# A change to a kernel

A Trainium2 kernel in raw Bass. Each change is traced through the code before it is run; then its result is given, and at the end why.

## The inputs

The reference program's inputs, by name, type and shape:

~~~text
x: float32 [4, 256, 128]
ctx_1024: float32 [4, 1601, 128]
mask_Bx1xSxS2_if1: int32 [4, 1, 256, 1601]
L0_xattn_Wqkv: float32 [384, 128]
L0_xattn_Wout: float32 [128, 128]
L0_xattn_b_out: float32 [128]
L0_xattn_Wgate: float32 [128, 128]
L0_xattn_b_gate: float32 [128]
L0_xattn_gamma: float32 [128]
L0_xattn_beta: float32 [128]
L0_ffn_weight: float32 [128, 128]
L0_ffn_aux_weight1: float32 [128, 128]
L0_ffn_aux_weight2: float32 [128, 128]
L0_ffn_bias: float32 [128]
L1_xattn_wq: float32 [128, 128]
L1_xattn_bq: float32 [128]
L1_xattn_wk: float32 [128, 128]
L1_xattn_bk: float32 [128]
L1_xattn_wv: float32 [128, 128]
L1_xattn_bv: float32 [128]
L1_xattn_wo: float32 [128, 128]
L1_xattn_bo: float32 [128]
L1_ffn_gate_W: float32 [128, 8]
L1_ffn_gate_b: float32 [8]
L1_ffn_expert_W: float32 [8, 128, 128]
L1_ffn_expert_b: float32 [8, 128]
~~~

## The kernel

This version passes the check below. Parts that the changes do not touch are left out, as marked.

~~~python
from contextlib import ExitStack, contextmanager
import concourse.bass as bass
from concourse import mybir
import numpy as np
NB, SQ, SK, D = 4, 256, 1601, 128
H, HD = 16, 8
E = 8
NT = NB * SQ
TS = 124
KT = (SK + TS - 1) // TS
LAST = SK - TS * (KT - 1)
ROWS = SK // KT
SKP = TS * KT
HG = 4
NG = H // HG
BASIS, WIN = 128, 12
TERMS = [(0, 0), (0, 1), (1, 0), (1, 1), (0, 2), (2, 0)]
BIAS_TERMS = [(0, 0), (0, 1), (1, 0), (1, 1), (2, 0)]
BIAS_ROWS = WIN * len(BIAS_TERMS)
HALF, H8 = 64, H // 2
# ... lines 21 to 23 left out
RUNS = [(t, min(t + 2, 13)) for t in range(0, 13, 2)]
NEAR = 42
# ... lines 26 to 42 left out
def stage(nc, G, carried=()):
    used = list(carried)
    def sem(name):
        used.append(nc.alloc_semaphore(name=f"{name}_again"))
        return used[-1]
    G["sem"] = sem
# ... lines 49 to 51 left out
CHUNKS = [(0, 1), (1, 5), (5, 9), (9, KT)]
# ... lines 53 to 69 left out
KEY_OFFSETS = (0, 3, 5)
# ... lines 71 to 77 left out
    for at, (b, n) in first.items():
# ... lines 79 to 89 left out
FOLD_AT = ((1, 7), (1, 8), (1, 9))
WIDE_FROM = NB - 1
VALUES_AT = {NB - 1: (2, 0, 3, 3, 0, 3, 3, 0, 3, 1, 3, 0, 3, 1, 3, 3, 3, 1, 3, 1, 3, 2, 2, 2, 2, 2),
# ... lines 93 to 99 stand in the diff
    first = sum(sum(LOOKS[i]) for i in LOOKS if i < j)
    ahead, after = LOOKS.get(j, (0, 0))
# ... lines 102 to 106 left out
    return steps.index(slot) if slot in steps else None
# ... lines 108 to 112 left out
def main_path(nc, G):
    ps, checks = G["ps"], G["checks"]
    kst, qst, ident, ones_mean = G["k_side"], G["q_side"], G["ident"], G["ones_mean"]
    UB, NJ = KT * NG, 2 * NB
    with ExitStack() as ctx:
        def sb(name, shape, dt=F32):
            return ctx.enter_context(nc.sbuf_tensor(name, shape, dt))
        sems = []
        def sem(name):
            sems.append(nc.alloc_semaphore(name=name))
# ... lines 123 to 135 stand in the diff
        zeros = sb("zeros", [128, 128], BF16)
# ... lines 137 to 143 stand in the diff
        x, xn, att = sb("x", [128, NT]), sb("xn", [128, NT]), sb("att", [128, NT])
# ... lines 145 to 167 left out
        beta_cols = G["beta_cols"]
        XT = 2 * NB
# ... lines 170 to 176 stand in the diff
        rs, rs_t, rs_row = sb("rstd", [128, 2, KT]), sb("rstd_turned", [KT, TS]), sb("rstd_rows", [128, KT])
# ... lines 178 to 199 left out
        tok_in, ct_in = ([sem(f"{a}_in{n}") for n in range(NC)] for a in ("tok", "ct"))
        table_in = [sem(f"table_in{n}") for n in range(NC)]
        bias_in = [sem(f"bias_in{n}") for n in range(3)]
        k_in = [sem(f"k_in{n}") for n in range(NC)]
        far_k_in, far_q_in = ([sem(f"far_{a}_in{n}") for n in range(4)] for a in "kq")
# ... lines 205 to 212 left out
        (scores_ready, probs_ready, probs_used, sums_copied, mask_seen, zeroed, den_ready, den_below, den_inside, batch_done,
         all_inside, checked) = (sem(n) for n in (
            "scores_ready", "probs_ready", "probs_used", "sums_copied", "mask_seen", "zeroed", "den_ready", "den_below", "den_inside",
            "batch_done", "all_inside", "checked"))
        (resid, post_aggr, post_var, post_normed, ffn_done, post_pow, o_diff, gated, q1_full, q1_hi, q1_rest, q1_mid, q1_lo, bz_summed,
         folds, gate_exp, gate_step, expert_sum) = (sem(n) for n in (
# ... lines 219 to 224 stand in the diff
            "prs_halved", "comb_ready", "comb_r_ready"))
        y_done = [sem(f"y_done{t}") for t in range(TT)]
        least_ready, lowest_ready = sem("least_ready"), sem("lowest_ready")
# ... lines 228 to 236 left out
        def rows_of(t):
            return LAST if t == KT - 1 else TS
        def columns(b):
            return slice(b * SQ, (b + 1) * SQ)
        def query_slot(j, run=0):
            return 2 * (j % 2) + (run % 2 if j < NB else 0)
        def far_queries(j, run=0):
# ... lines 244 to 262 left out
        def tensor_program(pe):
# ... lines 264 to 323 left out
            def keys(b, n, k):
                (t0, t1), (k_0, k_1) = CHUNKS[n], CHUNK_KEYS[n]
                w = k_1 - k_0
                if k == 0:
                    pe.wait_ge(cn_ready, NC * b + n + 1)
                    fill(LOW, "k0", b, n)
                    pe.matmul(ps[:, LOW, 0:w], w0c[:, 2, :], cn[:, k_0:k_1], start=True, stop=True).then_inc(made[LOW], 1)
                    fill(HIGH, "k1", b, n)
                    if b == 0 and n == 0:
                        pe.wait_ge(wk1_in, 16)
                    pe.matmul(ps[:, HIGH, 0:w], wk1[:], ct[:, k_0:k_1], start=True, stop=True).then_inc(made[HIGH], 1)
                else:
                    bank, tiles = (HIGH, LOW)[k - 1], range(t0 + 2 * (k - 1), min(t0 + 2 * k, t1))
                    fill(bank, "v", b, n)
                    for i, t in enumerate(tiles):
                        r = rows_of(t)
                        last = pe.matmul(ps[0:r, bank, 2 * D * i:2 * D * i + 2 * D], ct[:, TS * t:TS * t + r],
                                         wvv.rearrange("p l d -> p (l d)"), start=True, stop=True)
                    last.then_inc(made[bank], 1)
            def sample(j, c):
# ... lines 344 to 357 left out
                for h in range(H8):
                    for half, bank in enumerate((2 * c, 2 * c + 1) if j == 0 else (LOW, HIGH)):
                        rows = slice(HALF * half, HALF * half + SAMPLE_ROWS)
# ... lines 361 to 364 left out
            def turn_maxima(j):
# ... lines 366 to 373 left out
# ... lines 374 to 394 stand in the diff
                        pe.wait_ge(shift2_in, 32 * (j + 1))
                banks = (2 * (u % 2), 2 * (u % 2) + 1)
                for i in range(2):
                    for half, bank in enumerate(banks):
# ... lines 399 to 417 stand in the diff
# ... lines 418 to 542 left out
            def beside(j, slot):
                if j and slot == (3 if j < WIDE_FROM else 2):
                    pick(j - 1)
                if (j, slot) in TURN_RSTD_AT:
                    turn_rstd(TURN_RSTD_AT[j, slot])
                if (j, slot) in SPREAD_X_AT:
                    spread_queries(SPREAD_X_AT.index((j, slot)))
                if (j, slot) in QUERIES_AT:
                    other_queries(QUERIES_AT.index((j, slot)))
                if (j, slot) in CENTRE_X_AT:
                    centre_x(CENTRE_X_AT.index((j, slot)))
                if (j, slot) in FOLD_AT:
                    fold_weights(FOLD_AT.index((j, slot)))
                if keys_at(j, slot) is not None:
                    keys(*keys_at(j, slot))
                if j + 1 < NJ and slot in sample_at(j):
                    k = sample_at(j).index(slot)
                    if k < 2:
                        sample(j + 1, k)
                    else:
                        turn_maxima(j + 1)
                if gate_at(j, slot) is not None:
                    gate(j - 1, gate_at(j, slot))
                if (j, slot) in CENTRE_EXPERTS_AT:
                    centre_experts(CENTRE_EXPERTS_AT.index((j, slot)))
                if expert_at(j, slot) is not None:
                    experts(j - 5, expert_at(j, slot))
# ... lines 570 to 604 left out
            for u in range(0, NJ * UB, 2):
                j, pair = u // UB, u % UB // 2
# ... lines 607 to 616 stand in the diff
# ... lines 617 to 635 left out
        def sync_program(sp):
# ... lines 637 to 714 left out
            def store_output(b):
                if b:
                    sp.wait_ge(out_sem, 16 * TT * b)
                for t in range(TT):
                    sp.wait_ge(seen[LOW], side.of(LOW, "expert", b, t))
                    at = b * SQ + 128 * t
                    sp.dma_start(G["out"][at:at + 128], y[:, b % 2, t, :]).then_inc(out_sem, 16)
            def load_tables(n):
                k_0, k_1 = CHUNK_KEYS[n]
# ... lines 724 to 731 stand in the diff
# ... lines 732 to 982 left out
        def scalar_program(act):
            def exp(u):
                rows = rows_of(u % UB // NG)
                act.wait_ge(scores_ready, u + 1)
                if taken_ahead(u):
                    act.wait_ge(probs_used, taken_ahead(u))
                s = 2 * (u % 2)
                act.activation(probs_of(u)[0:rows, :], ps[0:rows, s:s + 2, :].rearrange("p a n -> p (a n)"), ACT.Exp)\
                   .then_inc(probs_ready, 1)
# ... lines 992 to 1044 left out
            def load_turned(b):
                bank, n = last_values(NC - 1)
                act.wait_ge(made[bank], side.of(bank, "v", b - 1, n))
                for n, (k_0, k_1) in ((0, (0, CHUNK_KEYS[1][1])), (2, (CHUNK_KEYS[2][0], SK))):
                    act.dma_start(ct[:, k_0:k_1], G["ctx_t"][b, :, k_0:k_1]).then_inc(ct_in[n], 16)
            def load_bulk(j, i):
# ... lines 1051 to 1054 left out
                elif (j, i) == (0, 3):
# ... lines 1056 to 1063 stand in the diff
                    load_turned(1)
# ... lines 1065 to 1072 left out
                elif (j, i) == (1, 15):
# ... lines 1074 to 1080 stand in the diff
            act.wait_ge(made[LOW], side.of(LOW, "weights"))
# ... lines 1082 to 1084 left out
            act.dma_start(tok[:, CHUNKS[2][0]:KT, :].rearrange("p t d -> p (t d)"), G["ctx_first"][:, D * CHUNKS[2][0]:]).then_inc(tok_in[2], 16)
            act.dma_start(ct[:, CHUNK_KEYS[2][0]:SK], G["ctx_t"][0, :, CHUNK_KEYS[2][0]:SK]).then_inc(ct_in[2], 16)
# ... lines 1087 to 1136 left out
            act.wait_ge(last_added, 1)
# ... lines 1138 to 1145 stand in the diff
                    dve.bn_stats(xst[:, t, :], xtok[:, t, :]).then_inc(x_stats, 1)
                dve.wait_ge(x_stats, t1)
                for t in range(t0, t1):
                    dve.bn_aggr(xmv[:, t, :], xst[:, t, :]).then_inc(x_aggr, 1)
                dve.wait_ge(x_aggr, t1)
                dve.tensor_scalar(rab[:, t0:t1, 0], xmv[:, t0:t1, 1], EPS, None, ALU.add).then_inc(x_var, 1)
                dve.tensor_scalar(rab[:, t0:t1, 1], xmv[:, t0:t1, 1], 1.0 + EPS, EPS * EPS, ALU.mult, ALU.add).then_inc(x_var, 1)
            def turn_first_queries():
                dve.wait_ge(spread, 1)
# ... lines 1155 to 1169 stand in the diff
                dve.tensor_tensor(q[:, cols], q[:, cols], q2[:, cols], ALU.add).then_inc(q_full, 1)
            def norm_queries(k):
                cols = slice(SQ, SQ + 512) if k == 0 else slice(SQ + 512, NT)
# ... lines 1173 to 1177 left out
            def turn_queries(k):
                three = lambda a: a.rearrange("p (b n) -> p b n", n=SQ)
                cols = slice(SQ, SQ + 512) if k == 0 else slice(SQ + 512, NT)
                width = cols.stop - cols.start
                low, high = (ps[:, LOW, :], ps[:, HIGH, :]) if k == 0 else (ps[:, LOW, 0:SQ], ps[:, LOW, SQ:2 * SQ])
                for bank in (LOW, HIGH)[0:2 - k]:
# ... lines 1184 to 1190 stand in the diff
                for bank in (LOW, HIGH)[0:2 - k]:
                    dve.sem_inc(seen[bank], 1)
                dve.tensor_tensor(q[:, cols], q[:, cols], q2[:, cols], ALU.add).then_inc(q_full, 1)
# ... lines 1194 to 1208 left out
            def token_stats(n):
                t0, t1 = CHUNKS[n]
                dve.wait_ge(tok_in[min(n, 2)], 16)
                for t in range(t0, t1):
                    r = rows_of(t)
                    dve.bn_stats(stats[0:r, t, :], tok[0:r, t, :]).then_inc(bn_done, 1)
                dve.wait_ge(bn_done, t1)
                for t in range(t0, t1):
                    r = rows_of(t)
                    dve.bn_aggr(mv[0:r, t, :], stats[0:r, t, :]).then_inc(aggr_done, 1)
# ... lines 1219 to 1229 stand in the diff
                    dve.bn_aggr(mv[0:r, t, :], stats[0:r, t, :]).then_inc(aggr_done, 1)
                dve.wait_ge(aggr_done, KT * (b + 1))
                if b > 1:
                    dve.wait_ge(r_out, 16 * (b - 1))
                dve.tensor_scalar(rs_row[:], mv[:, :, 1], EPS, None, ALU.add).then_inc(var_done, 1)
            def norm_context(n):
# ... lines 1236 to 1239 left out
                dve.tensor_tensor(cn[:, k_0:k_1], ct[:, k_0:k_1], ps[:, bank, 0:k_1 - k_0], ALU.mult).then_inc(cn_ready, 1)
            def copy_turned_rstd(b):
# ... lines 1242 to 1248 stand in the diff
                dve.wait_ge(table_in[n], 16)
                if c >= 2:
                    dve.wait_ge(lo0, max(c - 1, 2))
                dve.wait_ge(made[LOW], side.of(LOW, "k0", b, n))
                dve.scalar_tensor_tensor(out=ka[:, s, 0:w], in0=ps[:, LOW, 0:w], scalar=beta_cols[:, 2:3], in1=k_table[:, 2 * k_0:2 * k_0 + w],
                                         op0=ALU.add, op1=ALU.mult)
# ... lines 1255 to 1260 stand in the diff
                last.then_inc(seen[LOW], 1)
            def high_part(b, n):
                c, s = NC * b + n, n % 2
                w = CHUNK_KEYS[n][1] - CHUNK_KEYS[n][0]
                b2, n2 = chunk_before(b, n, 2)
                dve.wait_ge(k_in[n2], QL * (b2 + 1))
                dve.wait_ge(k0_out[s], 16 * (c // 2))
                dve.wait_ge(k0_full, c + 1)
                dve.tensor_copy(kp0[:, s, 0, 0:w], ka[:, s, 0:w]).then_inc(hi0, 1)
            def middle_part(b, n):
                c, s = NC * b + n, n % 2
                w = CHUNK_KEYS[n][1] - CHUNK_KEYS[n][0]
                dve.wait_ge(rest0, c + 1)
                dve.tensor_copy(kp0[:, s, 1, 0:w], ka[:, s, 0:w]).then_inc(mid0, 1)
            def both_values(b, n, k):
# ... lines 1276 to 1293 left out
                for p0, p1 in pieces:
                    r, nt = rows_of(p1 - 1), p1 - p0
                    at = 2 * D * (p0 - a0)
                    both = ps[0:r, bank, at:at + 2 * D * nt].rearrange("p (t l h d) -> p t l h d", l=2, h=H, d=HD)
                    dve.tensor_tensor(v[0:r, b % 2, p0:p1, :, 0:HD], both[:, :, 0],
# ... lines 1299 to 1312 stand in the diff
                dve.wait_ge(mask_in, 16 * (i + 1))
                at = 2 * NB + i
                dve.tensor_reduce(checks[:, at:at + 1], mask_q[:, 0:k_1 - k_0], AX.X, ALU.min, apply_absolute_value=True)\
# ... lines 1316 to 1330 left out
# ... lines 1331 to 1342 stand in the diff
                dve.tensor_copy(den[:], ps[:, HIGH, 0:SQ]).then_inc(seen[HIGH], 1)
# ... lines 1344 to 1360 left out
            def fold_weights(k):
# ... lines 1362 to 1373 left out
                else:
                    dve.wait_ge(made[LOW], side.of(LOW, "centred"))
                    dve.tensor_copy(w_123[:], ps[:, LOW, 0:128])
# ... lines 1377 to 1384 stand in the diff
                last.then_inc(seen[LOW], 1)
                dve.wait_ge(seen[LOW], side.of(LOW, "tokens", n))
                for t in range(TT):
                    last = dve.bn_aggr(pmv[:, t, :], pst[:, t, :])
                last.then_inc(post_aggr, 1)
                dve.wait_ge(post_aggr, n + 1)
# ... lines 1391 to 1396 stand in the diff
                dve.wait_ge(made[LOW], side.of(LOW, "spread", n))
                dve.tensor_tensor(ph[:], pg[:], ps[:, LOW, 0:SQ], ALU.mult).then_inc(seen[LOW], 1)
                dve.wait_ge(seen[LOW], side.of(LOW, "spread", n))
# ... lines 1400 to 1405 stand in the diff
# ... lines 1406 to 1410 left out
# ... lines 1411 to 1420 stand in the diff
# ... lines 1421 to 1639 left out
            deviations(*CHUNKS[3])
# ... lines 1641 to 1721 stand in the diff
# ... lines 1722 to 1724 left out
                if looks:
# ... lines 1726 to 1732 stand in the diff
# ... lines 1733 to 1758 left out
def load_keys(eng, G, layer, b, slot, done, terms=range(len(TERMS))):
# ... lines 1760 to 1762 left out
def layer_norm_x(nc, G, tag, src, dst):
    ps, ones_mean = G["ps"], G["ones_mean"]
    HALF, PER = NT // 2, NT // 256
# ... lines 1766 to 1768 left out
        sems = [G["sem"](f"{n}_{tag}") for n in
                ("ln_mean", "ln_centred", "ln_squared", "ln_var", "ln_dev", "ln_rstd", "ln_spread", "ln_normed")]
        mean, centred, squared, var, dev, rstd_ready, spread, normed = sems
        block = ctx.enter_context(nc.Block())
        def half(n):
            return slice(HALF * n, HALF * (n + 1))
# ... lines 1775 to 1815 left out
        loaded, filled = G["sem"]("reloaded"), G["sem"]("refilled")
# ... lines 1817 to 1839 left out
    ps = G["ps"]
# ... lines 1841 to 1843 left out
        q_ready, q_full, hi, rest, mid, lo, stored = (G["sem"](n) for n in (
            "q_ready_redo", "q_full_redo", "q_hi_redo", "q_rest_redo", "q_mid_redo", "q_lo_redo", "q_stored_redo"))
        block = ctx.enter_context(nc.Block())
        def half(n):
            return slice(NT // 2 * n, NT // 2 * (n + 1))
# ... lines 1849 to 1876 left out
def attention_full_maximum(nc, G, layer, att):
    ps = G["ps"]
    bias = layer == 0
    with ExitStack() as ctx:
        def sb(name, shape, dt=F32):
            return ctx.enter_context(nc.sbuf_tensor(f"{name}_redo{layer}", shape, dt))
        def sem(name):
            return G["sem"](f"{name}_redo_{layer}")
        kst, qst = G["k_side"], G["q_side"]
        p = sb("probs", [128, NG, HG * SQ])
        v = sb("values", [128, KT, H, VC])
        vfix = sb("v_tile", [128, 2, H, 32])
        zeros = sb("zeros", [128, 128], BF16)
# ... lines 1890 to 1893 left out
        num = sb("num", [128, SQ])
# ... lines 1895 to 1968 left out
            def exp(n, g, rows=TS):
                act.wait_ge(scores_ready, n + 1 + NG)
                act.wait_ge(probs_used, n + 1)
                s = g % 2
                act.activation(p[0:rows, g, :], ps[0:rows, 2 * s:2 * s + 2, :].rearrange("p a n -> p (a n)"),
                               ACT.Exp).then_inc(probs_ready, 1)
# ... lines 1975 to 2170 left out
    ps = G["ps"]
# ... lines 2172 to 2177 left out
            G["sem"](n) for n in
# ... lines 2179 to 2204 left out
                dve.tensor_scalar(ah[n], ah[n], G["beta_cols"][:, 4:5], None, ALU.add).then_inc(v_full, 1)
# ... lines 2206 to 2219 left out
    ps = G["ps"]
# ... lines 2221 to 2223 left out
        prod, hidden0, hidden1, tanh_done = (G["sem"](n) for n in ("prod", "hidden0", "hidden1", "tanh"))
# ... lines 2225 to 2252 left out
    ps = G["ps"]
    with ExitStack() as ctx:
        L = G["later"]
        v_full, prod = (G["sem"](n) for n in ("v_full", "o1_ps"))
# ... lines 2257 to 2271 left out
def experts(nc, G, x, xn, ew):
    ps = G["ps"]
    TT = NT // 128
    with ExitStack() as ctx:
        def sb(name, shape, dt=F32):
            return ctx.enter_context(nc.sbuf_tensor(f"{name}_again", shape, dt))
        def sem(name):
            return G["sem"](name)
# ... lines 2280 to 2295 left out
        fours, twos, ones = sem("fours"), sem("twos"), sem("ones")
# ... lines 2297 to 2340 left out
        def _(dve):
# ... lines 2342 to 2392 left out
            for t in range(TT):
# ... lines 2394 to 2402 left out
                dve.wait_ge(ones, t + 1)
                dve.wait_ge(base_ready, t + 1)
                dve.tensor_tensor(y[:, t, :], w[:, 0, :], w[:, E, :], ALU.add).then_inc(done, 1)
def all_again(nc, G):
    with ExitStack() as ctx:
        def sb(name, shape, dt=F32):
# ... lines 2409 to 2415 stand in the diff
        ew = sb("expert_w", [128, E * D])
        col = {n: columns[:, i:i + 1] for i, n in enumerate(COLUMNS)}
        G["later"] = {"wout": square["wout"][:], "wgate": square["wgate"][:], "wq": square["L1_wq"][:], "w_ffn": ffn,
                      "wo": square["L1_wo"][:], **col}
        G["last"] = {"gate_w": gw, "gate_b": gb, "expert_b": eb, "lower_index": lower}
# ... lines 2421 to 2427 stand in the diff
        run(layer_norm_x, "a", x, xn)
        run(attention_full_maximum, 0, att)
        run(gate_output, x, xn, att)
# ... lines 2431 to 2438 left out
def program(nc, G):
    with ExitStack() as ctx:
        def sb(name, shape, dt=F32):
            return ctx.enter_context(nc.sbuf_tensor(name, shape, dt))
        G["ps"] = ctx.enter_context(nc.psum_tensor("ps", [128, 8, 512], F32))
# ... lines 2444 to 2450 stand in the diff
        G["ident"] = G["centre_ident"][:, 1, :]
        G["beta_cols"] = sb("beta_products", [128, 5])
# ... lines 2453 to 2470 left out
def first_near(run):
    first = int((TS * RUNS[run][0] + 0.5) * BASIS / SK - 0.5)
    return min(2 * first + 1, SQ - NEAR) if run else 0
def shape_constants():
    def bf16(a):
        bits = a.astype(np.float32).view(np.uint32)
        near = (bits + 0x7FFF + (bits >> 16 & 1)) >> 16
# ... lines 2478 to 2483 left out
        at = (np.arange(n) + 0.5) * BASIS / n - 0.5
# ... lines 2485 to 2489 left out
    gq = (resize(SQ) @ base).T / (2 * SK)
    rk = np.rint(resize(SK) * (2 * SK))
    gp = parts(gq)
    rp = bf16((rk // 16 * 16).astype(np.float32))[0], bf16((rk % 16).astype(np.float32))[0]
    bias_q = np.zeros((2, HALF, KT, SQ), np.uint16)
    bias_k = np.zeros((2, HALF, SKP), np.uint16)
    for t in range(KT):
# ... lines 2497 to 2500 left out
        for n, (a, b) in enumerate(BIAS_TERMS):
            rows = slice(n * WIN, (n + 1) * WIN)
            bias_q[0, rows, t] = gp[a][w0:w0 + WIN]
# ... lines 2504 to 2510 stand in the diff
            out.append(bf16(rest.astype(np.float32))[0])
            rest = rest - (out[-1].astype(np.uint32) << 16).view(np.float32)
        return out
    hq, hk = resize(SQ), resize(SK)
    far_k, far_q = np.zeros((2, 2 * HD, SKP), np.uint16), np.zeros((len(RUNS) + 1, 2, 2 * HD, SQ), np.uint16)
    far_k[1, HD - 1::HD] = 0x3F80
    for run, (t0, t1) in enumerate(RUNS):
# ... lines 2518 to 2520 left out
        n0 = first_near(run)
# ... lines 2522 to 2554 left out
    half = HD // 2
# ... lines 2556 to 2565 left out
    lower = (np.arange(E)[None, :] < np.arange(E)[:, None]).astype(np.float32)
    return {
# ... lines 2568 to 2574 stand in the diff
def lay_out(v):
# ... lines 2576 to 2580 left out
    rows = np.concatenate([ctx, np.zeros((NB, 128 * KT - SK, D), ctx.dtype)], 1)
# ... lines 2582 to 2602 left out
def kernel(**inputs):
# ... lines 2604 to 2607 left out
# ... lines 2608 to 2614 stand in the diff
# ... lines 2615 to 2620 left out
~~~

## The check

Each version is built for the chip and then run in the instruction-level simulator with its race detector on. The run must end, and the outputs must be finite and agree with the reference within bounds. A version can fail by a data race, a semaphore race, a deadlock, NaN or inf, wrong values, a read of memory that it has not written, or a refusal by the build. The simulator fills memory that was never written with NaN and refuses most reads of bytes that still belong to an earlier tile.

## Change 1, to the kernel above

~~~diff
--- before.py
+++ after.py
@@ -93,7 +93,8 @@
              NB: (2, 0, 3, 3, 0, 3, 3, 0, 3, 1, 3, 0, 3, 1, 3, 2, 3, 2, 3, 2, 2, 0, 3, 1, 3, 3)}
 def values_at(j, pair):
     if j < WIDE_FROM:
-        return 2
+        last = 2 * NG * KT // 4 - 1
+        return (1 if j == 0 else 0) if pair == 0 else (3 if j == 0 else 4) if pair == last else 2
     return VALUES_AT.get(j, (2, 0, 3, 3, 1, 0, 3, 3, 3, 2, 2, 1, 3, 1, 3, 1, 3, 0, 3, 1, 3, 1, 3, 1, 3, 3))[pair]
 LOOKS = {1: (0, 1), 2: (0, 1), NB - 1: (1, 2), NB: (1, 3), NB + 1: (1, 3), NB + 2: (1, 2)}
 def looks_of(j):
@@ -123,13 +124,13 @@
             return sems[-1]
         def weights(name, *shape):
             return sb(f"{name}_sb", list(shape) or [128, 128])
-        near = sb("bias_near", [128, KT, NEAR], BF16)
-        p = sb("probs", [128, 4, HG * SQ])
+        near = sb("near_factor", [128, KT, NEAR])
+        p, p_fifth = sb("probs", [128, 4, HG * SQ]), sb("probs_fifth", [128, HG * SQ])
         def prob_slot(u):
-            return u % 4 if u < WIDE_FROM * UB else (u - WIDE_FROM * UB) % 7
+            return u % 4 if u < UB else (u - UB) % 5 if u < WIDE_FROM * UB else (u - WIDE_FROM * UB) % 8
         def probs_of(u):
             slot = prob_slot(u)
-            return p[:, slot, :] if slot < 4 else (ct[:], cn[:], tok[:].rearrange("p t d -> p (t d)"))[slot - 4][:, 0:HG * SQ]
+            return p[:, slot, :] if slot < 4 else (p_fifth[:], ct[:], cn[:], tok[:].rearrange("p t d -> p (t d)"))[slot - 4][:, 0:HG * SQ]
         def taken_ahead(u):
             return max((w + 1 for w in range(max(u - 8, 0), u) if prob_slot(w) == prob_slot(u)), default=0)
         v = sb("values", [128, 2, KT, H, VC])
@@ -137,7 +138,7 @@
         mx = sb("sample_max", [128, 2, H])
         shift = sb("shift", [H, SQ], BF16)
         oacc = sb("out_sums", [128, 2 * 512])
-        num, den, inside = sb("num", [128, SQ]), sb("den", [128, SQ]), sb("inside", [128, SQ], BF16)
+        num, den, inside = p_fifth[:, 2 * SQ:3 * SQ], sb("den", [128, SQ]), sb("inside", [128, SQ], BF16)
         inv = sb("inverse", [128, SQ])
         least, half_prs = sb("least", [128, 1]), sb("half_post_rstd", [128, 2])
         lowest = sb("lowest", [1, 1])
@@ -170,7 +171,7 @@
         xtok, q, q2 = oacc[:].rearrange("p (t d) -> p t d", d=D), att, post
         xst, xmv = sb("x_stats", [128, XT, 6]), sb("x_mean_var", [128, XT, 2])
         rab = sb("x_rstd", [128, XT, 2])
-        q_table = sb("q_table_sb", [128, 2, SQ])
+        q_table = p_fifth[:, 0:2 * SQ].rearrange("p (i n) -> p i n", n=SQ)
         q_cos, q_sin = q_table[:, 0, :], q_table[:, 1, :]
         tok, ct, cn = sb("ctx_tokens", [128, KT, D]), sb("ctx_turned", [128, SK]), sb("ctx_normed", [128, SK])
         stats, mv = sb("row_stats", [128, KT, 6]), sb("mean_var", [128, KT, 2])
@@ -219,6 +220,7 @@
             "residual", "post_aggr", "post_var", "post_normed", "ffn_done", "post_pow", "o_diff", "gated", "q1_full", "q1_hi", "q1_rest",
             "q1_mid", "q1_lo", "bz_summed", "folds", "gate_exp", "gate_step", "expert_sum"))
         first_made, first_seen = sem("first_sample"), sem("first_maxima")
+        near_weighed = sem("near_weighed")
         (e_stats, e_aggr, e_var, gw_centred, last_made, last_scaled, last_sum, last_added, last_step, rank_step, prs_halved, comb_ready,
          comb_r_ready) = (sem(n) for n in (
             "e_stats", "e_aggr", "e_var", "gate_w_centred", "last_made", "last_scaled", "last_sum", "last_added", "last_step", "rank_step",
@@ -374,21 +376,19 @@
                 last.then_inc(made[LOW], 1)
             def scores(u):
                 j, t, g = u // UB, u % UB // NG, u % NG
-                bias, n = j < NB, [t0 for t0, _ in CHUNKS].index(t) if t in [t0 for t0, _ in CHUNKS] else None
+                far, n = j < NB, [t0 for t0, _ in CHUNKS].index(t) if t in [t0 for t0, _ in CHUNKS] else None
                 width = rows_of(t)
                 at = slice(TS * t, TS * t + width)
                 if u >= 2:
                     pe.wait_ge(probs_ready, u - 1)
                 if u % UB == 0:
                     pe.wait_ge(shift_in, 32 * (j + 1))
-                if bias and n and g == 0:
+                if far and n and g == 0:
                     pe.wait_ge(k_in[n], QL * (j + 1))
                 run = t // 2
-                if u < UB and g == 0 and t in (0, 1, 5):
-                    pe.wait_ge(bias_in[(0, 1, 5).index(t)], 32)
-                    if t:
-                        pe.wait_ge(far_k_in[(0, 1, 5).index(t)], 32)
-                if bias and g == 0 and t % 2 == 0 and t:
+                if u < UB and g == 0 and t in (1, 5):
+                    pe.wait_ge(far_k_in[(1, 5).index(t) + 1], 32)
+                if far and g == 0 and t % 2 == 0 and t:
                     pe.wait_ge(far_q_in[query_slot(j, run)], far_queries(j, run))
                     if run == 1:
                         pe.wait_ge(q2_in, QL * (j + 1))
@@ -399,19 +399,16 @@
                         rows = slice(HALF * half, HALF * half + HALF)
                         last = pe.matmul(ps[0:width, bank, SQ * i:SQ * (i + 1)], kst[rows, j % 2, 2 * g + i, at],
                                          qst[rows, query_slot(j, run), 2 * g + i, :], start=i == 0, stop=True, skip_group_check=True)
-                if bias:
-                    for half, bank in enumerate(banks):
-                        rows = slice(HALF * half, HALF * half + HALF)
-                        last = pe.matmul(ps[0:width, bank, :].rearrange("p (i n) -> p i n", n=SQ)[:, :, first_near(run):first_near(run) + NEAR],
-                                         G["bias_w"][rows, at], near[rows, t:t + 1, :].broadcast_to((HALF, 2, NEAR)),
-                                         start=False, stop=True, skip_group_check=True)
                 last.then_inc(scores_ready, 1)
             def values(u):
                 j, t, g = u // UB, u % UB // NG, u % NG
                 rows = rows_of(t)
                 if u in (0, 2):
                     pe.wait_ge(cn_ready, 3 + u // 2)
-                pe.wait_ge(probs_ready, u + 1)
+                if j < NB:
+                    pe.wait_ge(near_weighed, u + 1)
+                else:
+                    pe.wait_ge(probs_ready, u + 1)
                 if j < NB and g == 0 and t in [t0 for t0, _ in CHUNKS]:
                     bank, n = last_values([t0 for t0, _ in CHUNKS].index(t))
                     pe.wait_ge(seen[bank], side.of(bank, "v", j, n))
@@ -607,10 +604,13 @@
                 for w in (u + 2, u + 3):
                     if w < NJ * UB:
                         scores(w)
-                beside(j, 2 * pair)
+                if j >= WIDE_FROM:
+                    beside(j, 2 * pair)
                 for i in range(values_at(j, pair)):
                     values(taken)
                     taken += 1
+                if j < WIDE_FROM:
+                    beside(j, 2 * pair)
                 beside(j, 2 * pair + 1)
             keep_busy(3)
             pick(NJ - 1)
@@ -724,8 +724,7 @@
                 sp.dma_start(k_table[:, 2 * k_0:2 * k_1], G["k_table"][:, 2 * k_0:2 * k_1]).then_inc(table_in[n], 16)
             def load_bias(n):
                 t0, t1 = ((0, 1), (1, 5))[n]
-                sp.dma_start(G["bias_w"][:, TS * t0:TS * t1], G["bias_k"][:, TS * t0:TS * t1]).then_inc(bias_in[n], 16)
-                sp.dma_start(near[:, t0:t1, :], G["near_q"][:, t0:t1, :]).then_inc(bias_in[n], 16)
+                sp.dma_start(near[:, t0:t1, :], G["near_factor"][:, t0:t1, :]).then_inc(bias_in[n], 16)
             load_tokens(0)
             load_turned_chunk(0)
             sp.dma_start(xtok[:, 0:2, :], G["x_tok"][:, 0:2, :]).then_inc(xtok_in, 16)
@@ -1056,8 +1055,7 @@
                     act.dma_start(x[:, SQ:NT], G["x_t"][:, SQ:NT]).then_inc(xrest_in, 16)
                 elif (j, i) == (0, 4):
                     place_far_keys(act, 0, 2)
-                    act.dma_start(G["bias_w"][:, TS * 5:SKP], G["bias_k"][:, TS * 5:SKP]).then_inc(bias_in[2], 16)
-                    act.dma_start(near[:, 5:KT, :], G["near_q"][:, 5:KT, :]).then_inc(bias_in[2], 16)
+                    act.dma_start(near[:, 5:KT, :], G["near_factor"][:, 5:KT, :]).then_inc(bias_in[2], 16)
                 elif (j, i) == (0, 6):
                     load_token_rows(1)
                 elif (j, i) == (0, 16):
@@ -1074,7 +1072,7 @@
                     load_token_rows(3)
             act.dma_start(w0_gb, G["w0_gb"]).then_inc(w0_in, 16)
             act.dma_start(G["centre_ident"][:], G["centre_ident_in"]).then_inc(ident_in, 16)
-            act.dma_start(q_table[:], G["q_table"]).then_inc(q_tab_in, 16)
+            act.dma_start(q_table, G["q_table"]).then_inc(q_tab_in, 16)
             act.dma_start(wvg_columns[:], G["wvg_columns"]).then_inc(beta_in, 16)
             act.dma_start(w0c[:, 4:6, :], G["wv_wk"]).then_inc(wk1_in, 16)
             act.preload_act_table(ACT.Exp)
@@ -1138,8 +1136,20 @@
             act.activation(y[:, (NB - 1) % 2, TT - 1, :], ps[:, ACC, 0:D], ACT.Copy).then_inc(y_done[TT - 1], 1)
             redo_of["ACT"] = read_redo(act)
         def vector_program(dve):
-            def half(n):
-                return slice(512 * n, 512 * n + 512)
+            weighed = 0
+            def weigh_near(j, i):
+                nonlocal weighed
+                while weighed < UB * j + i:
+                    b, t, g = weighed // UB, weighed % UB // NG, weighed % NG
+                    n0, rows = first_near(t // 2), rows_of(t)
+                    if b == 0 and g == 0 and t in (0, 1, 5):
+                        dve.wait_ge(bias_in[(0, 1, 5).index(t)], 16)
+                    at = probs_of(weighed)[0:rows, :].rearrange("p (h n) -> p h n", n=SQ)[:, :, n0:n0 + NEAR]
+                    dve.wait_ge(probs_ready, weighed + 1)
+                    dve.tensor_tensor(at, at, near[0:rows, t:t + 1, :].broadcast_to((rows, HG, NEAR)), ALU.mult).then_inc(near_weighed, 1)
+                    weighed += 1
+            def near_by(j, slot):
+                weigh_near(j, min(2 * (slot // 2) + 2, UB))
             def x_deviations(t0, t1):
                 dve.wait_ge(xtok_in if t0 == 0 else xtok_rest_in, 16)
                 for t in range(t0, t1):
@@ -1155,15 +1165,15 @@
                 dve.wait_ge(qa_ps, 1)
                 dve.wait_ge(q_tab_in, 16)
                 cols = slice(0, SQ)
-                dve.tensor_copy(num[:], ps[:, 3, 0:SQ]).then_inc(qa_scaled, 1)
+                dve.tensor_copy(num, ps[:, 3, 0:SQ]).then_inc(qa_scaled, 1)
                 dve.wait_ge(qa_scaled, 1)
-                dve.tensor_tensor(q[:, cols], ps[:, 2, 0:SQ], num[:], ALU.mult).then_inc(qa_scaled, 1)
-                dve.tensor_tensor(q2[:, cols], ps[:, 2, SQ:2 * SQ], num[:], ALU.mult).then_inc(qa_scaled, 1)
+                dve.tensor_tensor(q[:, cols], ps[:, 2, 0:SQ], num, ALU.mult).then_inc(qa_scaled, 1)
+                dve.tensor_tensor(q2[:, cols], ps[:, 2, SQ:2 * SQ], num, ALU.mult).then_inc(qa_scaled, 1)
                 dve.wait_ge(qa_scaled, 2)
-                dve.scalar_tensor_tensor(out=q[:, cols], in0=q[:, cols], scalar=beta_cols[:, 0:1], in1=q_cos[:],
+                dve.scalar_tensor_tensor(out=q[:, cols], in0=q[:, cols], scalar=beta_cols[:, 0:1], in1=q_cos,
                                          op0=ALU.add, op1=ALU.mult).then_inc(rot_a, 1)
                 dve.wait_ge(qa_scaled, 3)
-                dve.scalar_tensor_tensor(out=q2[:, cols], in0=q2[:, cols], scalar=beta_cols[:, 1:2], in1=q_sin[:],
+                dve.scalar_tensor_tensor(out=q2[:, cols], in0=q2[:, cols], scalar=beta_cols[:, 1:2], in1=q_sin,
                                          op0=ALU.add, op1=ALU.mult).then_inc(rot_b, 1)
                 dve.wait_ge(rot_a, 1)
                 dve.wait_ge(rot_b, 1)
@@ -1184,7 +1194,7 @@
                     dve.wait_ge(made[bank], side.of(bank, "q", k))
                 for out, src, i, table, done in ((q, low, 0, q_cos, rot_a), (q2, high, 1, q_sin, rot_b)):
                     dve.scalar_tensor_tensor(out=three(out[:, cols]), in0=three(src), scalar=beta_cols[:, i:i + 1],
-                                             in1=table[:].unsqueeze(1).broadcast_to((128, width // SQ, SQ)), op0=ALU.add, op1=ALU.mult)\
+                                             in1=table.unsqueeze(1).broadcast_to((128, width // SQ, SQ)), op0=ALU.add, op1=ALU.mult)\
                        .then_inc(done, 1)
                 dve.wait_ge(rot_a, k + 2)
                 dve.wait_ge(rot_b, k + 2)
@@ -1219,11 +1229,15 @@
             def deviations(t0, t1):
                 dve.wait_ge(aggr_done, t1)
                 dve.tensor_scalar(rs[0:TS, 0, t0:t1], mv[0:TS, t0:t1, 1], EPS, None, ALU.add).then_inc(var_done, 1)
-            def row_deviations(b):
+            def row_deviations(b, j, slot):
+                near_by(j, slot)
                 dve.wait_ge(tok_all_in, 16 * b)
                 for t in range(KT):
+                    if t == 7:
+                        near_by(j, slot)
                     r = ROWS + (t < SK - KT * ROWS)
                     dve.bn_stats(stats[0:r, t, :], tok[0:r, t, :]).then_inc(bn_done, 1)
+                near_by(j, slot + 1)
                 dve.wait_ge(bn_done, KT * (b + 1))
                 for t in range(KT):
                     r = ROWS + (t < SK - KT * ROWS)
@@ -1242,7 +1256,8 @@
                 dve.wait_ge(made[HIGH], side.of(HIGH, "rstd", b))
                 dve.tensor_copy(rs[0:TS, b % 2, :], ps[0:TS, HIGH, 0:KT]).then_inc(seen[HIGH], 1)
                 dve.wait_ge(seen[HIGH], side.of(HIGH, "rstd", b))
-            def rotate_keys(b, n):
+            def rotate_keys(b, n, j=0, slot=-2):
+                near_by(j, slot)
                 c, s = NC * b + n, n % 2
                 k_0, k_1 = CHUNK_KEYS[n]
                 w = k_1 - k_0
@@ -1255,6 +1270,8 @@
                 if c:
                     dve.wait_ge(k0_full, c)
                 for to in range(0, 128, 32):
+                    if to == 64 and slot >= 0:
+                        weigh_near(j, min(2 * (slot // 2) + 3, UB))
                     at = to ^ 32
                     last = dve.scalar_tensor_tensor(out=kb[to:to + 32, 0:w], in0=ps[at:at + 32, LOW, 0:w], scalar=beta_cols[at:at + 32, 2:3],
                                                     in1=k_table[at:at + 32, 2 * k_0 + w:2 * k_1], op0=ALU.add, op1=ALU.mult)
@@ -1299,14 +1316,18 @@
                                       rs[0:r, b % 2, p0:p1].unsqueeze(2).unsqueeze(3).broadcast_to((r, nt, H, HD)), ALU.mult)
                     last = dve.tensor_copy(v1s[0:r, s, p0 - t0:p1 - t0, :, 0:HD], both[:, :, 1])
                 last.then_inc(seen[bank], 1)
-            def keys(b, n):
-                rotate_keys(b, n)
-                rest_of_keys(b, n)
-            def rest_of_keys(b, n):
+            def keys(b, n, j, slot):
+                rotate_keys(b, n, j, slot)
+                rest_of_keys(b, n, j, slot)
+            def rest_of_keys(b, n, j, slot):
+                near_by(j, slot + KEY_OFFSETS[1])
                 both_values(b, n, 0)
+                near_by(j, slot + KEY_OFFSETS[1] + 1)
                 high_part(b, n)
                 if KEY_STEPS[n] > 2:
+                    near_by(j, slot + KEY_OFFSETS[2])
                     both_values(b, n, 1)
+                near_by(j, slot + KEY_OFFSETS[2] + 1)
                 middle_part(b, n)
             def look_at_mask(i):
                 _, k_0, k_1 = MASK_PIECES[i % 4]
@@ -1331,12 +1352,18 @@
             def copy_sums(j):
                 if j:
                     dve.wait_ge(made[HIGH], side.of(HIGH, "pick", j - 1))
+                if j < NB:
+                    weigh_near(j, UB)
                 for n in range(2 if j < NJ - 1 else 1):
                     dve.wait_ge(probs_used, UB * (j + 1) - 2 + 2 * n)
                     dve.tensor_copy(oacc[:, 512 * n:512 * n + 512], ps[:, ACC + n, :]).then_inc(sums_copied, 1)
             def take_sums(j):
+                if j < NB - 1:
+                    near_by(j + 1, 3)
                 dve.wait_ge(made[HIGH], side.of(HIGH, "pick", j))
                 dve.reciprocal(inv[:], ps[:, HIGH, 0:SQ]).then_inc(den_ready, 1)
+                if j < NB - 1:
+                    near_by(j + 1, 4)
                 dve.wait_ge(made[LOW], side.of(LOW, "pick", j))
                 dve.wait_ge(den_ready, j + 1)
                 dve.tensor_tensor(att[:, columns(j % NB)], ps[:, LOW, 0:SQ], inv[:], ALU.mult).then_inc(seen[LOW], 1)
@@ -1377,8 +1404,10 @@
                     dve.tensor_copy(late["L1_wq"][:], ps[:, LOW, 128:256]).then_inc(seen[LOW], 1)
                     dve.wait_ge(seen[LOW], side.of(LOW, "centred"))
                     dve.sem_inc(folds, 1)
-            def post_norm(b, k, what):
+            def post_norm(b, k, what, at):
                 n = 2 * b + k
+                if b + 1 < NB:
+                    near_by(b + 1, at[0])
                 dve.wait_ge(made[LOW], side.of(LOW, "tokens", n))
                 for t in range(TT):
                     last = dve.bn_stats(pst[:, t, :], ps[:, LOW, 128 * t:128 * t + 128])
@@ -1391,6 +1420,8 @@
                 dve.tensor_scalar(prs[:], pmv[:, :, 1], EPS, None, ALU.add).then_inc(post_var, 1)
                 dve.wait_ge(made[HIGH], side.of(HIGH, what, b))
                 dve.tensor_copy(pg[:], ps[:, HIGH, 0:SQ]).then_inc(seen[HIGH], 1)
+                if b + 1 < NB:
+                    near_by(b + 1, at[1])
                 if k == 0 and b:
                     dve.wait_ge(q1_lo, b)
                 dve.wait_ge(seen[HIGH], side.of(HIGH, what, b))
@@ -1400,6 +1431,9 @@
                 dve.sem_inc(post_normed, 1)
             def gate(b):
                 cols = columns(b)
+                j, at = b + 1, (8, 14, 18, 22, 26) if b == NB - 2 else (38, 40, 43, 45, 48)
+                if j < NB:
+                    near_by(j, at[0])
                 dve.wait_ge(made[LOW], side.of(LOW, "o", b))
                 dve.tensor_scalar(po[:], ps[:, LOW, 0:SQ], folded[:, 0:1], None, ALU.add).then_inc(seen[LOW], 1)
                 dve.wait_ge(seen[LOW], side.of(LOW, "o", b))
@@ -1411,10 +1445,12 @@
                 dve.wait_ge(gated, b + 1)
                 dve.scalar_tensor_tensor(out=x[:, cols], in0=po[:], scalar=0.5, in1=x[:, cols], op0=ALU.mult, op1=ALU.add)\
                    .then_inc(resid, 1)
-                post_norm(b, 0, "ffn")
+                post_norm(b, 0, "ffn", at[1:3])
+                if j < NB:
+                    near_by(j, at[2] + 1)
                 dve.wait_ge(ffn_done, b + 1)
                 dve.tensor_tensor(x[:, cols], x[:, cols], ph[:], ALU.add).then_inc(resid, 1)
-                post_norm(b, 1, "q1")
+                post_norm(b, 1, "q1", at[3:5])
             def second_queries(b):
                 dve.wait_ge(post_normed, 2 * b + 2)
                 dve.tensor_scalar(ph[:], ph[:], col["bq"], float(np.float32(1.0 / np.sqrt(HD))), ALU.add, ALU.mult).then_inc(q1_full, 1)
@@ -1641,81 +1677,105 @@
             for k in range(2):
                 both_values(0, 1, k)
             norm_context(3)
-            rotate_keys(0, 2)
+            rotate_keys(0, 2, 0, 2)
+            near_by(0, 3)
             x_deviations(2, XT)
-            both_values(0, 2, 0)
-            high_part(0, 2)
-            both_values(0, 2, 1)
-            middle_part(0, 2)
-            row_deviations(1)
-            rotate_keys(0, 3)
+            rest_of_keys(0, 2, 0, 2)
+            row_deviations(1, 0, 8)
+            rotate_keys(0, 3, 0, 8)
+            near_by(0, 11)
             both_values(0, 3, 0)
+            near_by(0, 12)
             high_part(0, 3)
             both_values(0, 3, 1)
+            near_by(0, 14)
             norm_queries(0)
             middle_part(0, 3)
+            near_by(0, 15)
             turn_queries(0)
+            near_by(0, 17)
             norm_queries(1)
+            near_by(0, 18)
             turn_queries(1)
+            near_by(0, 20)
             rest_of_queries(1)
             norm_x(0)
+            near_by(0, 22)
             copy_turned_rstd(1)
             low_queries(1)
-            keys(1, 0)
-            keys(1, 1)
+            keys(1, 0, 0, 24)
+            keys(1, 1, 0, 28)
             norm_x(1)
             for c in range(2):
+                near_by(0, 35 + 2 * c)
                 sample_maxima(1, c)
+            near_by(0, 39)
             make_shift(1)
-            row_deviations(2)
-            keys(1, 2)
-            rotate_keys(1, 3)
+            row_deviations(2, 0, 39)
+            keys(1, 2, 0, 40)
+            rotate_keys(1, 3, 0, 46)
+            near_by(0, 49)
             both_values(1, 3, 0)
             copy_sums(0)
             both_values(1, 3, 1)
             high_part(1, 3)
+            near_by(1, 0)
             middle_part(1, 3)
             for j in range(1, NB - 1):
                 take_sums(j - 1)
+                near_by(j, 6)
                 copy_turned_rstd(j + 1)
                 if j == 1:
                     for k in range(3):
+                        near_by(j, FOLD_AT[k][1])
                         fold_weights(k)
                 else:
                     check_sums(j - 1)
-                keys(j + 1, 0)
+                at = (10, 14, 20, 26) if j == 1 else (7, 11, 18, 25)
+                keys(j + 1, 0, j, at[0])
                 if j == 1:
+                    near_by(j, at[1])
                     check_sums(j - 1)
-                keys(j + 1, 1)
+                keys(j + 1, 1, j, at[1])
                 if j > 1:
                     query_high(j - 2)
-                    rotate_keys(j + 1, 2)
+                    rotate_keys(j + 1, 2, j, at[2])
                     query_middle(j - 2)
-                    rest_of_keys(j + 1, 2)
+                    rest_of_keys(j + 1, 2, j, at[2])
                 else:
-                    row_deviations(j + 2)
-                    keys(j + 1, 2)
-                keys(j + 1, 3)
+                    row_deviations(j + 2, j, at[2])
+                    keys(j + 1, 2, j, at[2])
+                keys(j + 1, 3, j, at[3])
                 for c in range(2):
+                    near_by(j, 33 + 2 * c)
                     sample_maxima(j + 1, c)
+                near_by(j, 37)
                 make_shift(j + 1)
                 for i in looks_of(j)[1]:
                     look_at_mask(i)
                 gate(j - 1)
+                near_by(j, 50)
                 second_queries(j - 1)
                 copy_sums(j)
             for j in range(NB - 1, NJ):
                 take_sums(j - 1)
                 if j == NB - 1:
                     query_parts(j - 2)
+                    near_by(j, 6)
                 check_sums(j - 1)
                 looks = [i for part in looks_of(j) for i in part]
                 if looks:
+                    if j == NB - 1:
+                        near_by(j, 8)
                     look_at_mask(looks[0])
                 if j <= NB:
                     gate(j - 1)
+                    if j == NB - 1:
+                        near_by(j, 28)
                     second_queries(j - 1)
                     query_parts(j - 1)
+                    if j == NB - 1:
+                        near_by(j, 32)
                 else:
                     project(j - NB - 1)
                     token_norm(j - NB - 1)
@@ -1726,7 +1786,11 @@
                     look_at_mask(looks[1])
                 if j < NJ - 1:
                     for c in range(2):
+                        if j == NB - 1:
+                            near_by(j, 34 + 4 * c)
                         sample_maxima(j + 1, c)
+                    if j == NB - 1:
+                        near_by(j, 42)
                     make_shift(j + 1)
                     look_at_mask(looks[2])
                 if j == NB:
@@ -2409,7 +2473,7 @@
             return ctx.enter_context(nc.sbuf_tensor(f"{name}_again", shape, dt))
         x, xn, att = sb("x", [128, NT]), sb("xn", [128, NT]), sb("att", [128, NT])
         G["ones_row"], G["eps"] = sb("ones_row", [1, 128]), sb("eps", [128, 1])
-        G["bias_g"] = sb("bias_g", [128, KT, SQ], BF16)
+        G["bias_g"], G["bias_w"] = sb("bias_g", [128, KT, SQ], BF16), sb("bias_w", [128, SKP], BF16)
         square = {n: sb(n, [128, 128]) for n in ("wout", "wgate", "L1_wq", "L1_wo")}
         ffn, columns = sb("ffn", [128, 3, 128]), sb("columns", [128, len(COLUMNS)])
         gw, gb, eb, lower = sb("gate_w", [128, E]), sb("gate_b", [128, E]), sb("expert_b", [E, D]), sb("lower", [128, E, E])
@@ -2421,7 +2485,7 @@
         reload(nc, G, x, [(square[n][:], G[n]) for n in square] + [
             (ffn[:], G["ffn"]), (columns[:], G["columns"]), (gw[:], G["gate_w"]), (gb[:], G["gate_b"].broadcast_to((128, E))),
             (eb[:], G["expert_b"]), (lower[:], G["lower_index"]), (ew[:], G["expert_w"].rearrange("p e d -> p (e d)")),
-            (G["bias_g"][:], G["bias_q"])])
+            (G["bias_g"][:], G["bias_q"]), (G["bias_w"][:], G["bias_k"])])
         def run(part, *args):
             with stage(nc, G):
                 part(nc, G, *args)
@@ -2444,7 +2508,6 @@
         G["ones_mean"] = sb("ones_mean", [128, 128])
         G["k_side"] = sb("k_side", [128, 2, H8, SKP], BF16)
         G["q_side"] = sb("q_side", [128, 4, H8, SQ], BF16)
-        G["bias_w"] = sb("bias_w", [128, SKP], BF16)
         G["checks"] = sb("checks", [128, 6 * NB])
         G["redo"] = sb("redo", [1, 1], I32)
         G["centre_ident"], G["pick"] = sb("centre_ident", [128, 2, 128]), sb("pick", [128, 2, HG * HD])
@@ -2504,7 +2567,10 @@
             bias_k[0, rows, k0:k1] = rp[b][k0:k1, w0:w0 + WIN].T
     bias_q[1], bias_k[1] = (np.roll(a[0], HALF - BIAS_ROWS, axis=0) for a in (bias_q, bias_k))
     bias_q, bias_k = bias_q.reshape(128, KT, SQ), bias_k.reshape(128, SKP)
-    near_q = np.stack([bias_q[:, t, first_near(t // 2):first_near(t // 2) + NEAR] for t in range(KT)], 1)
+    bias = np.concatenate([rk, np.zeros((SKP - SK, BASIS))]).reshape(KT, TS, BASIS) @ gq
+    near_factor = np.ones((128, KT, NEAR), np.float32)
+    for t in range(KT):
+        near_factor[0:TS, t] = np.exp(bias[t, :, first_near(t // 2):first_near(t // 2) + NEAR])
     def fine_parts(a):
         out, rest = [], a
         for _ in range(3):
@@ -2568,7 +2634,7 @@
         "k_table": np.concatenate([a[:, k_0:k_1] for k_0, k_1 in CHUNK_KEYS
                                    for a in (cos.astype(np.float32), sin.astype(np.float32)[np.arange(D) ^ 32])], 1),
         "q_table": np.stack([(cos[:, :SQ] * scale).astype(np.float32), (sin[:, :SQ] * scale).astype(np.float32)], 1),
-        "bias_q": bias_q, "bias_k": bias_k, "near_q": near_q, "far_q": far_q, "far_k": far_k,
+        "bias_q": bias_q, "bias_k": bias_k, "near_factor": near_factor, "far_q": far_q, "far_k": far_k,
         "centre_ident_in": np.stack([np.eye(D) - 1.0 / D, np.eye(D)], 1).astype(np.float32), "pick_in": pick,
         "lower_index": np.ascontiguousarray(np.broadcast_to(lower, (128, E, E))),
     }
@@ -2608,7 +2674,7 @@
     nc = bacc.Bacc("TRN2", target_bir_lowering=False, num_devices=1)
     G = {k: nc.dram_tensor(f"in_{k}", a.shape, mybir.dt.from_np(a.dtype), kind="ExternalInput").ap()
          for k, a in arrays.items()}
-    for k in ("bias_q", "bias_k", "near_q", "far_q", "far_k"):
+    for k in ("bias_q", "bias_k", "far_q", "far_k"):
         G[k] = G[k].bitcast(BF16)
     G["out"] = nc.dram_tensor("out", (NT, D), F32, kind="ExternalOutput").ap()
     G["k_dram"] = nc.dram_tensor("k_scratch", (2, NB, 128, 3, SK), BF16).ap()
~~~

### Trace

**Step 1. Diff in order.**
- `values_at`: for j<3, pairs 0 and 25 take 1/3 (j=0) or 0/4; other pairs take 2.
- `near` becomes fp32 and `p_fifth` is new. `prob_slot` is mod 4, then 5, then 8.
- `num` and `q_table` become slices of `p_fifth`.
- New semaphore `near_weighed`.
- `scores`: bias matmuls and `bias_in` waits go; `far_k_in` is re-indexed. `values` waits on `near_weighed` for j<NB.
- PE loop: `beside(j, 2 * pair)` moves behind `values` for j<3.
- `load_bias` and ACT (0,4): one DMA per piece instead of two.
- Vector: `half` goes; `weigh_near`/`near_by` are added and threaded through keys, rows, gate, sums and the main order.
- `bias_w` moves to `all_again` and is reloaded; `near_factor` replaces `near_q` on the host.

**Step 2. Values counts.** UB = 13*4 = 52, giving 26 pairs, and `last = 104 // 4 - 1 = 25`. j=0 takes 1+24*2+3 = 52; j=1 and 2 take 0+48+4 = 52. `VALUES_AT[3]` has running sums 2,2,5,8,8,11,14,14,17,18,21,21,24,25,28,31,34,35,38,39,42,44,46,48,50,52, so j=3 also takes 52. No value is skipped.

**Step 3. Does any exp overwrite a slot in use?**
- For j=0, u=4 sees w=0 in slot 0.
- u=52 finds w=48; u=56 is the first slot 4, and its window 48..55 has no match, so there is no probability to protect.
- u=57 finds 52 and waits 53.
- At u=156, slot 0 matches 152.
- u=160 is slot 4, but its last holder is 151, outside the window 152..159, so the wait is 0. Is 151 still being read? exp(159) on the same ACT queue has slot 3, matches 155 and waits `probs_used` 156, which covers `values(151)`. This is ordered.
- Beyond that mod 8 has reuse distance 8, which the window includes. ct, cn and tok are first reused at 161, 162 and 163, one later than before.

**Step 4. Is `p_fifth` free of `num` and `q_table` at u=56?** The table is read in `turn_first_queries` and `turn_queries(0/1)`, each followed by `dve.wait_ge(rot_a, ...)` and `rot_b`. `num` is read by two multiplies counted in `qa_scaled`, waited to 3. exp(56) waits `scores_ready` 57; `scores(52)` waited `shift_in` 64, which follows `make_shift(1)`, behind `turn_queries(1)` in the vector order. The DMA into `q_table` is waited through `q_tab_in`. Other uses of `num` in left-out lines are not visible.

**Step 5. In-place weighing.** Each multiply waits `probs_ready` weighed+1 and increments `near_weighed`; `values(u)` waits u+1. The next exp into that slot comes after `probs_used`, hence after the weighing. Operands are one [rows,4,42] fp32 view as input and output, and a step-0 broadcast of `near`, both SBUF from partition 0, legal on VectorE. Input and output coincide element for element. Rows are 124, or 113 at t=12.

**Step 6. Loads of `near`.** The pieces 0:1, 1:5 and 5:13 each raise `bias_in[n]` by 16; the vector waits 16 at t=0, 1 and 5 for b=0. The Trainium skill says a DMA's full 16 means its data landed. `far_k_in[(1,5).index(t)+1]` gives 1 and 2, the same as before.

**Step 7. Can PE and vector block each other for j=0?** Pair p issues scores 2p+2 and 2p+3, then values 2p-1 and 2p, then slots 2p and 2p+1. A slot in pair p therefore needs 2p+1 weighed. `near_by` at pair p weighs 2p+2, up to item 2p+1, whose scores come in pair p-1. exp(2p+1) needs item 2p-3 used, taken in pair p-1 before its `beside`. With p=1: weighed 4, exp(3) needs no use. With p=12 (slot 24): 26 weighed; exp(25) needs 21 used, taken in pair 11. The extra `weigh_near` in `rotate_keys` reaches item 2p+2, scored in pair p before its slots; it needs item 2p-2, taken in pair p-1. Each is available without later vector work.

**Step 8. The same for j=1 and 2.** Pair p takes 2p-2 and 2p-1; exp(2p+1) with five slots needs 2p-4, taken in pair p-1. A slot in pair p needs 2p weighed and 2p+2 are. In pair 25 four values need all 52: `copy_sums` calls `weigh_near(j, UB)` before waiting `probs_used`, and `near_by(j, 50)` does so too. Scores 52(j+1) need the shift made earlier in the vector order.

**Step 9. j=3.** Here slots 2p come before values. `take_sums(2)` weighs 4, then waits pick at slot 2, which needs 2. Sums never exceed 2p+2 (pair 3: 8, pair 6: 14, pair 16: 34), so each `near_by` suffices.

**Step 10. Is the row load at (0,6) reachable?** `row_deviations(1, 0, 8)` weighs 10, then waits `tok_all_in`, issued by ACT at `(0, 6)`. With 10 weighed, values up to 9 run, so exp(13) can complete and pair 6 is reachable if the index is a pair. Step counts there and ACT's other waits are left out.

**Step 11. Start-up.** Calls with slot -2 weigh nothing: 2*(-1)+2 = 0. `beside(0,0)` now waits for `values(0)`, so `near_weighed` 1. Nothing before `rotate_keys(0, 2, 0, 2)` weighs; `both_values(0, 1, k)` and `norm_context(3)` must be made before the loop. The lines that place them are left out; the first printed slot for keys is 2, which is in pair 1. Left as a possibility.

**Step 12. Values.** exp(s)·exp(b) equals exp(s+b). `rk` padded to 1612 and reshaped (13,124,128) times `gq` gives the bias at key 124t+r, as `at` indexes keys. The denominator comes from the same weighed probabilities. Unused partitions hold 1.0.

**Step 13. Space and redo.** Per partition +4096+1092-1024-2048-3224 bytes is a shrinkage. `bias_w` is filled in `reload` from `bias_k`, still bitcast to BF16. `half` in left-out vector code is not visible.

**Step 14. Weighing.** No printed line breaks. The riskiest new access is exp(160) over `p_fifth`, closed by exp(159)'s wait on `probs_used` 156. The remaining danger is a cycle through unseen slots, above all at start-up, so deadlock ranks second. The forecast is that the version passes.

Verdict before the run: it passes the check (chance of passing: 69 in 100).

### Result

The version passed the check. It also gave the right result on a Trainium2 chip.

## Why change 1 passed

A near version deadlocked:

~~~text
DeadlockException: Deadlock detected!
simulate(): machine quiescent with 32 timeline(s) still parked — deadlock:
  core 0 I-5422: parked on SemWait { wait: SyncWait { sync_type: semaphore, id: 187, ant_name: Some("rs_ready"), wait_mode: sem_ge_imm, wait_value: Some(6), wait_reg: None }, receive_overhead_ns: 0 }
  core 0 I-5912: parked on SemWait { wait: SyncWait { sync_type: semaphore, id: 186, ant_name: Some("var_done"), wait_mode: sem_ge_imm, wait_value: Some(6), wait_reg: None }, receive_overhead_ns: 35 }
[cut]
~~~

From that version to this one:

~~~diff
--- before.py
+++ after.py
@@ -1235,8 +1235,8 @@
                 for t in range(KT):
                     if t == 7:
-                        near_by(b - 1, slot)
+                        near_by(j, slot)
                     r = ROWS + (t < SK - KT * ROWS)
                     dve.bn_stats(stats[0:r, t, :], tok[0:r, t, :]).then_inc(bn_done, 1)
-                near_by(b - 1, slot + 1)
+                near_by(j, slot + 1)
                 dve.wait_ge(bn_done, KT * (b + 1))
                 for t in range(KT):
~~~

The easiest place to break is a row pass that prepares a later batch: `row_deviations(2, 0, 39)` and, for j=1, `row_deviations(j + 2, j, at[2])`. There `b` names the batch of tokens and `j` the attention step the PE is in. `near_by(j, slot)` keeps `weigh_near` to products the PE can already have scored.

The near version differs only in its `near_by(b - 1, ...)`. For the first call, with 1, 0, 8, b-1 equals j. For the second, `near_by(1, 39)` means a target of 52+40 = 92 while the PE is in step 0. The Vector queue then waits for `probs_ready` of products up to 91. Product 72 (t=5 of step 1) needs `k_in[2]`, which follows `keys(1, 2, 0, 40)`, later on the same queue. The passing target is 40.

The message has waits at `var_done` 6 and `rs_ready` 6. Likely `deviations` gives four, `row_deviations(1, 0, 8)` the fifth and the stuck second call would give the sixth; only one of the four `deviations` calls is printed. The Vector instruction itself is not in the shown message. The rule comes from the code: a queue must not wait for work that needs its own later instructions.

The trace in hindsight. Steps 7 and 8 decided it, showing that each `near_by` target lies within what the PE has scored. They assume the step passed is the one the PE is in; step 10 checked only `row_deviations(1, 0, 8)`, where b-1 and j agree, so the calls that the near version broke were never walked. Step 9's sums, step 3's slots and step 13's net of -1108 bytes recount correctly. Step 4's other uses of `num`, step 10's index, step 11's start-up order and step 13's `half` rested on left-out lines; the pass settles them for the simulated run.

To carry over. When in-order work is threaded into helpers that prepare a later batch, check at every call that the progress target uses the step now running, not the batch being prepared, and that nothing it waits for needs later work on the same queue.
